# Edge-sum accumulation of the last part: PSUM evacuation on ScalarE and adds into `sums` on GpSimd, through staging space in the `pay` buffers

A Trainium2 kernel in raw Bass, reviewed for correctness before it was run.

## The reference

~~~python
import numpy as np
import jax
import jax.numpy as jnp
def _softmax(x, axis=-1):
    return jax.nn.softmax(x, axis=axis)
def _gelu(x):
    return jax.nn.gelu(x, approximate=True)
def _silu(x):
    return jax.nn.silu(x)
def _sigmoid(x):
    return jax.nn.sigmoid(x)
def _layernorm(x, axis=-1, eps=1e-05):
    m = jnp.mean(x, axis=axis, keepdims=True)
    v = jnp.var(x, axis=axis, keepdims=True)
    return (x - m) / jnp.sqrt(v + eps)
def _scatter_add(tgt, idx, src, axis=0):
    return tgt.at[idx].add(src)
def _segment_sum(src, seg, n):
    return jax.ops.segment_sum(src, seg, n)
kernel_name = 'mk_gnn_ffn_d1_gnn_r8_a1a64c'
def setup_inputs(seed: int=0):
    np.random.seed(seed)
    _w = jnp.asarray
    def _rec_inputs():
        import jax
        import jax.numpy as jnp
        _gk = jax.random.key(seed)
        x = -0.0003713 + 1 * jax.random.normal(jax.random.fold_in(_gk, 1), (12500, 256), jnp.float32)
        _s = jax.random.randint(jax.random.fold_in(_gk, 2), (100000,), 0, 12500, jnp.int32)
        _d = jax.random.randint(jax.random.fold_in(_gk, 3), (100000,), 0, 12500, jnp.int32)
        _loop = jnp.arange(12500, dtype=jnp.int32)
        src = jnp.concatenate([_s, _d, _loop])
        dst = jnp.concatenate([_d, _s, _loop])
        _o = jnp.argsort(dst, stable=True)
        src = src[_o]
        dst = dst[_o]
        edge_attr_32 = 0.000189758 + 1.00013 * jax.random.normal(jax.random.fold_in(_gk, 11), (212500, 32), jnp.float32)
        return (x, src, dst, edge_attr_32)
    x, src, dst, edge_attr_32 = _rec_inputs()
    def _L0_gnn_setup():
        import jax, jax.numpy as jnp
        import numpy as np
        N_NODES = 6250
        N_EDGES = 200000
        IN_CH = 256
        ADAPTER = 64
        EDGE_DIM = 32
        key = jax.random.key(seed)
        ks = jax.random.split(key, 12)
        s = lambda k, shape: jax.random.normal(k, shape, dtype=jnp.float32) * 0.05
        x = jax.random.normal(ks[0], (N_NODES, IN_CH), dtype=jnp.float32)
        edge_index = jax.random.randint(ks[1], (2, N_EDGES), 0, N_NODES, dtype=jnp.int64)
        edge_attr = jax.random.normal(ks[2], (N_EDGES, EDGE_DIM), dtype=jnp.float32)
        return {'x': x, 'edge_index': edge_index, 'edge_attr': edge_attr, 'W_down': s(ks[3], (ADAPTER, IN_CH)), 'b_down': jnp.zeros((ADAPTER,), jnp.float32), 'W_time': s(ks[4], (ADAPTER, EDGE_DIM)), 'b_time': jnp.zeros((ADAPTER,), jnp.float32), 'W_fusion': s(ks[5], (ADAPTER, 2 * ADAPTER)), 'b_fusion': jnp.zeros((ADAPTER,), jnp.float32), 'W_up': s(ks[6], (IN_CH, ADAPTER)), 'b_up': jnp.zeros((IN_CH,), jnp.float32)}
    _L0_gnn_all = _L0_gnn_setup()
    _L0_gnn_in = {k: v for k, v in _L0_gnn_all.items() if k in ('W_down', 'b_down', 'W_time', 'b_time', 'W_fusion', 'b_fusion', 'W_up', 'b_up')}
    del _L0_gnn_all
    def _L0_ffn_setup():
        import jax, jax.numpy as jnp
        import numpy as np
        B, A = (512, 8)
        IN, OUT = (256, 256)
        SH1, SH2 = (256, 128)
        EH1, EH2 = (128, 64)
        E, TOPK = (4, 2)
        def _shared_mlp(x, W1, b1, W2, b2, W3, b3):
            h = jax.nn.relu(x @ W1 + b1)
            h = jax.nn.relu(h @ W2 + b2)
            return h @ W3 + b3
        def _experts_mlp(x, eW1, eb1, eW2, eb2, eW3, eb3):
            h = jax.nn.relu(jnp.einsum('baf,efh->ebah', x, eW1) + eb1[:, None, None, :])
            h = jax.nn.relu(jnp.einsum('ebah,ehg->ebag', h, eW2) + eb2[:, None, None, :])
            o = jnp.einsum('ebag,ego->ebao', h, eW3) + eb3[:, None, None, :]
            return jnp.moveaxis(o, 0, -1)
        key = jax.random.key(seed)
        ks = jax.random.split(key, 16)
        s = 0.05
        return {'x': jax.random.normal(ks[0], (B, A, IN), jnp.float32), 'sW1': jax.random.normal(ks[1], (IN, SH1), jnp.float32) * s, 'sb1': jnp.zeros((SH1,), jnp.float32), 'sW2': jax.random.normal(ks[2], (SH1, SH2), jnp.float32) * s, 'sb2': jnp.zeros((SH2,), jnp.float32), 'sW3': jax.random.normal(ks[3], (SH2, OUT), jnp.float32) * s, 'sb3': jnp.zeros((OUT,), jnp.float32), 'eW1': jax.random.normal(ks[4], (E, IN, EH1), jnp.float32) * s, 'eb1': jnp.zeros((E, EH1), jnp.float32), 'eW2': jax.random.normal(ks[5], (E, EH1, EH2), jnp.float32) * s, 'eb2': jnp.zeros((E, EH2), jnp.float32), 'eW3': jax.random.normal(ks[6], (E, EH2, OUT), jnp.float32) * s, 'eb3': jnp.zeros((E, OUT), jnp.float32), 'gW': jax.random.normal(ks[7], (IN, E), jnp.float32) * s, 'gb': jnp.zeros((E,), jnp.float32)}
    _L0_ffn_all = _L0_ffn_setup()
    _L0_ffn_in = {k: v for k, v in _L0_ffn_all.items() if k in ('sW1', 'sb1', 'sW2', 'sb2', 'sW3', 'sb3', 'eW1', 'eb1', 'eW2', 'eb2', 'eW3', 'eb3', 'gW', 'gb')}
    del _L0_ffn_all
    return {'x': x, 'src': src, 'dst': dst, 'edge_attr_32': edge_attr_32, 'L0_gnn_W_down': _L0_gnn_in['W_down'], 'L0_gnn_b_down': _L0_gnn_in['b_down'], 'L0_gnn_W_time': _L0_gnn_in['W_time'], 'L0_gnn_b_time': _L0_gnn_in['b_time'], 'L0_gnn_W_fusion': _L0_gnn_in['W_fusion'], 'L0_gnn_b_fusion': _L0_gnn_in['b_fusion'], 'L0_gnn_W_up': _L0_gnn_in['W_up'], 'L0_gnn_b_up': _L0_gnn_in['b_up'], 'L0_ffn_sW1': _L0_ffn_in['sW1'], 'L0_ffn_sb1': _L0_ffn_in['sb1'], 'L0_ffn_sW2': _L0_ffn_in['sW2'], 'L0_ffn_sb2': _L0_ffn_in['sb2'], 'L0_ffn_sW3': _L0_ffn_in['sW3'], 'L0_ffn_sb3': _L0_ffn_in['sb3'], 'L0_ffn_eW1': _L0_ffn_in['eW1'], 'L0_ffn_eb1': _L0_ffn_in['eb1'], 'L0_ffn_eW2': _L0_ffn_in['eW2'], 'L0_ffn_eb2': _L0_ffn_in['eb2'], 'L0_ffn_eW3': _L0_ffn_in['eW3'], 'L0_ffn_eb3': _L0_ffn_in['eb3'], 'L0_ffn_gW': _L0_ffn_in['gW'], 'L0_ffn_gb': _L0_ffn_in['gb']}
def reference(x, src, dst, edge_attr_32, L0_gnn_W_down, L0_gnn_b_down, L0_gnn_W_time, L0_gnn_b_time, L0_gnn_W_fusion, L0_gnn_b_fusion, L0_gnn_W_up, L0_gnn_b_up, L0_ffn_sW1, L0_ffn_sb1, L0_ffn_sW2, L0_ffn_sb2, L0_ffn_sW3, L0_ffn_sb3, L0_ffn_eW1, L0_ffn_eb1, L0_ffn_eW2, L0_ffn_eb2, L0_ffn_eW3, L0_ffn_eb3, L0_ffn_gW, L0_ffn_gb):
    import jax
    import jax.numpy as jnp
    def _L0_gnn_ref(x, edge_index, edge_attr, W_down, b_down, W_time, b_time, W_fusion, b_fusion, W_up, b_up):
        import jax, jax.numpy as jnp
        import numpy as np
        N_NODES = 6250
        N_EDGES = 200000
        IN_CH = 256
        ADAPTER = 64
        EDGE_DIM = 32
        n = x.shape[0]
        node_feat = jax.nn.relu(x @ W_down.T + b_down)
        time_feat = jax.nn.relu(edge_attr @ W_time.T + b_time)
        src = edge_index[0]
        sums = jax.ops.segment_sum(time_feat, src, num_segments=n)
        counts = jax.ops.segment_sum(jnp.ones((time_feat.shape[0],), jnp.float32), src, num_segments=n)
        node_time_feat = sums / jnp.maximum(counts, 1.0)[:, None]
        combined = jnp.concatenate([node_feat, node_time_feat], axis=-1)
        fused = jax.nn.relu(combined @ W_fusion.T + b_fusion)
        out = fused @ W_up.T + b_up
        return x + out
    def _L0_ffn_ref(x, sW1, sb1, sW2, sb2, sW3, sb3, eW1, eb1, eW2, eb2, eW3, eb3, gW, gb):
        import jax, jax.numpy as jnp
        import numpy as np
        B, A = (512, 8)
        IN, OUT = (256, 256)
        SH1, SH2 = (256, 128)
        EH1, EH2 = (128, 64)
        E, TOPK = (4, 2)
        def _shared_mlp(x, W1, b1, W2, b2, W3, b3):
            h = jax.nn.relu(x @ W1 + b1)
            h = jax.nn.relu(h @ W2 + b2)
            return h @ W3 + b3
        def _experts_mlp(x, eW1, eb1, eW2, eb2, eW3, eb3):
            h = jax.nn.relu(jnp.einsum('baf,efh->ebah', x, eW1) + eb1[:, None, None, :])
            h = jax.nn.relu(jnp.einsum('ebah,ehg->ebag', h, eW2) + eb2[:, None, None, :])
            o = jnp.einsum('ebag,ego->ebao', h, eW3) + eb3[:, None, None, :]
            return jnp.moveaxis(o, 0, -1)
        all_out = _experts_mlp(x, eW1, eb1, eW2, eb2, eW3, eb3)
        shared = _shared_mlp(x, sW1, sb1, sW2, sb2, sW3, sb3)
        gates = jax.nn.softmax(x @ gW + gb, axis=-1)
        topv, topi = jax.lax.top_k(gates, TOPK)
        topw = jax.nn.softmax(topv, axis=-1)
        sel = jnp.take_along_axis(all_out, topi[:, :, None, :], axis=-1)
        gated = jnp.sum(sel * topw[:, :, None, :], axis=-1)
        return shared + gated
    edge_index = jnp.stack([src, dst])
    x = x + _L0_gnn_ref(_layernorm(x, axis=-1), edge_index, edge_attr_32, L0_gnn_W_down, L0_gnn_b_down, L0_gnn_W_time, L0_gnn_b_time, L0_gnn_W_fusion, L0_gnn_b_fusion, L0_gnn_W_up, L0_gnn_b_up)
    x = x + _L0_ffn_ref(_layernorm(x, axis=-1)[None], L0_ffn_sW1, L0_ffn_sb1, L0_ffn_sW2, L0_ffn_sb2, L0_ffn_sW3, L0_ffn_sb3, L0_ffn_eW1, L0_ffn_eb1, L0_ffn_eW2, L0_ffn_eb2, L0_ffn_eW3, L0_ffn_eb3, L0_ffn_gW, L0_ffn_gb)[0]
    return x
_drawn_inputs = setup_inputs
def setup_inputs(seed=0):
    import zlib
    import numpy as np
    out = dict(_drawn_inputs(seed))
    spreads = {'L0_gnn_b_down': (0.0, 2.0),
     'L0_gnn_b_time': (0.0, 2.0),
     'L0_gnn_b_fusion': (0.0, 0.46),
     'L0_gnn_b_up': (0.0, 0.1),
     'L0_ffn_sb1': (0.0, 0.789),
     'L0_ffn_sb2': (0.0, 0.377),
     'L0_ffn_sb3': (0.0, 0.1),
     'L0_ffn_eb1': (0.0, 2.0),
     'L0_ffn_eb2': (0.0, 0.8),
     'L0_ffn_eb3': (0.0, 0.1),
     'L0_ffn_gb': (0.0, 0.708)}
    factors = {'edge_attr_32': 8.0, 'L0_gnn_W_time': 8.0}
    for name, (base, spread) in spreads.items():
        noise = np.random.default_rng([zlib.crc32(name.encode()), seed]).standard_normal(out[name].shape)
        drawn = base * np.exp(spread * noise) if base else spread * noise
        out[name] = jnp.asarray(drawn.astype(out[name].dtype))
    for name, factor in factors.items():
        out[name] = (out[name] * factor).astype(out[name].dtype)
    return out
~~~

## The kernel before

This version passed the check below.

Parts that the change does not touch are left out, as marked.

~~~python
from contextlib import ExitStack
import concourse.bass as bass
import numpy as np
from concourse import mybir
P = 128
TILES_A_GROUP = 2
GROUPS_A_STEP = 4
GROUPS_A_SET = 104
SETS = 8
BLOCK = 3
NODES_A_BUCKET = 256
SETS_OF_SORT = (1, 1, 2, 2, 2)
def weight_columns(d, a, ed, sh1, sh2, e, h1, h2, out):
    k = d // P
    return {
        "wd": (P, (k, a)), "wt": (3 * ed + 1, (3 * a,)), "wf_node": (2 * a, (2 * a,)), "wf_time": (2 * a, (2 * a,)), "wu": (2 * a, (d,)), "b_u": (P, (d,)),
        "w1": (P, (k, sh1)), "we1": (P, (e, k, h1)), "w2": (P, (k, sh2)), "w3": (P, (out,)), "we2": (P, (e, h2)),
        "we3": (P, (e // 2, out)), "b3": (9 * (e + 1), (out,)), "b3_part": (9 * (e + 1), (3,)), "spread": (9 * (e + 1), (e // 2, P)), "wg": (P, (k, e)), "bg": (P, (e,)),
        "b_d": (2 * a, (1,)), "b_f": (2 * a, (1,)), "b_1": (P, (k,)), "b_2": (P, (1,)), "b_e1": (P, (e,)), "b_e2": (P, (e // 2,)),
    }
def gnn_ffn(nc, x, src_e, src_g, attr, weights, dims, out):
    f32r, f16, u16 = mybir.dt.float32r, mybir.dt.float16, mybir.dt.uint16
    f32, bf16, i32 = mybir.dt.float32, mybir.dt.bfloat16, mybir.dt.int32
    ALU, ACT, AX = mybir.AluOpType, mybir.ActivationFunctionType, mybir.AxisListType
    N, D = x.shape
    D, A, ED, SH1, SH2, E_, H1, H2, OUT = dims
    NT = -(-N // P)
    ET = src_e.shape[1]
    GT, GS, GP = TILES_A_GROUP, GROUPS_A_STEP, GROUPS_A_SET
    G = GT * P
    NGR = ET // GT
    TS = GT * GS
    NS = ET // TS
    SPS = GP // GS
    assert NGR == SETS * GP and NS == SETS * SPS
    HB = NODES_A_BUCKET // P
    NB = -(-NT // HB)
    SH = NODES_A_BUCKET.bit_length() - 1
    RG = (G + NB * (BLOCK - 1)) // BLOCK
    assert RG <= P and NB + 2 <= P
    SETS_OF_PART = (2, 2, 2, 2)
    NPARTS, NSORTS = len(SETS_OF_PART), len(SETS_OF_SORT)
# ... lines 43 to 47 left out
    CH, CL, CR = 128, 3, 1
    CSH = CH.bit_length() - 1
# ... lines 50 to 53 left out
    ONE, MID, LOW, LO, PW = A, A + 2, 2 * A + 2, 3 * A + 2, 3 * A + 4
    ROW = BLOCK * PW
    SW = A + 1
    BW = HB * SW
    Z = 16
    ENDS = CH // Z
    NSMALL = Z.bit_length() - 1
    NZ = NSMALL + ENDS
    N_ZERO_WRITES = NSMALL + ENDS // 2
    ZERO_ROWS = 64
    assert NB + CL - 1 <= ZERO_ROWS and ENDS % 2 == 0 and 2 * ZERO_ROWS == P
    ONES_AT = 3 * ED
    TN = 4
    NG = -(-NT // TN)
    K = D // P
    assert (A, D, H1, H2, E_, SH1, SH2, OUT) == (64, 256, 128, 64, 4, 256, 128, 256)
    EPS = 1e-5
    BIG = float(1 << 17)
    nt = [min(TN, NT - TN * g) for g in range(NG)]
    rows = [[min(P, N - (TN * g + t) * P) for t in range(nt[g])] for g in range(NG)]
    tables = [nc.dram_tensor(f"table{k}", (n * CH, ROW), bf16, kind="Internal").ap() for k, n in enumerate(n_ch)]
    fused_dram = nc.dram_tensor("fused_node", (NG * P, TN * P // 2), f32, kind="Internal").ap()
    x_ln = nc.dram_tensor("x_ln", (NG * P, TN * D), f32, kind="Internal").ap()
    with ExitStack() as ctx:
        def sb(name, shape, dt):
            return ctx.enter_context(nc.sbuf_tensor(name, shape, dt))
        def sem(name):
            return ctx.enter_context(nc.semaphore(name))
        NATTR, NPAY, NROWS, NDEST, NTB, NSLOT, NXA, NIB = 3, 3, 9, 4, 4, 3, 3, 4
        s_w, s_src, s_src_g, s_src_rest, s_zero_ends, s_ends_up = sem("s_w"), sem("s_src"), sem("s_src_g"), sem("s_src_rest"), sem("s_zero_ends"), sem("s_ends_up")
        s_attr = [sem(f"s_attr{i}") for i in range(NATTR)]
        s_scatter = [sem(f"s_scatter{i}") for i in range(NROWS)]
        s_fused_out = [sem(f"s_fused_out{i}") for i in range(2)]
        s_fused_in = [sem(f"s_fused_in{i}") for i in range(2)]
        s_table = [sem(f"s_table{i}") for i in range(NTB)]
        s_x = [sem(f"s_x_in{i}") for i in range(NXA)]
        s_xln = [sem(f"s_xln{i}") for i in range(2)]
        s_xln_in = [sem(f"s_xln_in{i}") for i in range(2)]
        s_out = [sem(f"s_out{i}") for i in range(2)]
        s_iota, s_zeros, s_const, s_narrow, s_attr_one, s_units = sem("s_iota"), sem("s_zeros"), sem("s_const"), sem("s_narrow"), sem("s_attr_one"), sem("s_units")
        s_hi, s_lo_all, s_keys, s_one = sem("s_hi"), sem("s_lo_all"), sem("s_keys"), sem("s_one")
        s_in_bucket, s_bucket_ps, s_size, s_size_ps = sem("s_in_bucket"), sem("s_bucket_ps"), sem("s_size"), sem("s_size_ps")
        s_sort, s_code_ps, s_codes = sem("s_sort"), sem("s_code_ps"), sem("s_codes")
        s_z, s_high, s_less_high, s_mid, s_less_mid, s_low, s_lo = (sem(f"s_{n}") for n in ("z", "high", "less_high", "mid", "less_mid", "low", "lo"))
        s_slot, s_begun, s_dest_ps, s_dest, s_moved, s_rows = (sem(f"s_{n}") for n in ("slot", "begun", "dest_ps", "dest", "moved", "rows"))
        s_b3, s_w1 = sem("s_b3"), sem("s_w1")
        s_hot, s_sum_ps, s_added = sem("s_hot"), sem("s_sum_ps"), sem("s_added")
        s_stat_a, s_mv_a, s_sd_a, s_rs_a = sem("s_stat_a"), sem("s_mv_a"), sem("s_sd_a"), sem("s_rs_a")
        s_xn_a, s_xs_a, s_xt_ps, s_xt_a = sem("s_xn_a"), sem("s_xs_a"), sem("s_xt_ps"), sem("s_xt_a")
        s_down, s_nf_a, s_fuse_a, s_fused_a = sem("s_down"), sem("s_nf_a"), sem("s_fuse_a"), sem("s_fused_a")
        s_minus_half, s_w5_zero, s_w5_one, s_xs_up, s_w5_rows = sem("s_minus_half"), sem("s_w5_zero"), sem("s_w5_one"), sem("s_xs_up"), sem("s_w5_rows")
        s_mean, s_ntf_ps, s_ntf_t, s_fuse_ps = sem("s_mean"), sem("s_ntf_ps"), sem("s_ntf_t"), sem("s_fuse_ps")
        s_pre, s_fused, s_up, s_x1 = sem("s_pre"), sem("s_fused"), sem("s_up"), sem("s_x1")
        s_stat, s_mv, s_var_eps, s_rs, s_xn = sem("s_stat"), sem("s_mv"), sem("s_var_eps"), sem("s_rs"), sem("s_xn")
        s_y_ps, s_yt, s_yt_top, s_yt_high, s_yt_low = sem("s_y_ps"), sem("s_yt"), sem("s_yt_top"), sem("s_yt_high"), sem("s_yt_low")
        s_gate_ps, s_logits, s_gm, s_ge, s_top = sem("s_gate_ps"), sem("s_logits"), sem("s_gm"), sem("s_ge"), sem("s_top")
        s_exp_gap, s_weigh, s_w5, s_w5_ps, s_w5_t = sem("s_exp_gap"), sem("s_weigh"), sem("s_w5"), sem("s_w5_ps"), sem("s_w5_t")
        s_hid_ps, s_hid, s_spread, s_mul = sem("s_hid_ps"), sem("s_hid"), sem("s_spread"), sem("s_mul")
        s_out_ps, s_o = sem("s_out_ps"), sem("s_o")
        w_all = sb("w_all", list(weights.shape), f32)
        views, at, starts = {}, 0, {}
        for name, (used, shape) in weight_columns(*dims).items():
            free = int(np.prod(shape))
            v = w_all[0:used, at:at + free]
            starts[name] = at
            at += free
            if len(shape) > 1:
                names = "abc"[:len(shape)]
# ... lines 122 to 134 left out
        HIGH_BITS = -(1 << 12)
        we3 = views["we3"]
        b3, b3_part = views["b3"], views["b3_part"]
        S = 9 * (E_ + 1)
# ... lines 139 to 156 left out
        SUMS = (NB + 1) * BW
# ... lines 158 to 162 left out
        ARENA = 31840
# ... lines 164 to 183 left out
        NGM, NCM = max(ng), max(n_ch)
        FIRST = parts[0][1] * TS
# ... lines 186 to 207 left out
        SM = max(SETS_OF_SORT)
# ... lines 209 to 214 left out
        TC = CL * CR * BLOCK
# ... lines 216 to 296 left out
        moved = ctx.enter_context(nc.psum_tensor("moved", [P, 4 * 512], f32))
        bank = [moved[:, 512 * i:512 * (i + 1)] for i in range(4)] + [ctx.enter_context(nc.psum_tensor(f"bank{i}", [P, 512], f32)) for i in range(4, 8)]
# ... lines 299 to 310 left out
        SIZE = {name: i + 1 for i, name in enumerate((
            "cnt", "halved", "n_blocks", "blocks_to", "rows_i", "chunks_i", "rows_f", "chunks", "first", "row0", "begin", "place", "placed", "started", "hop_f", "hop0", "hop1",
            "raised", "units_i", "odd", "units_f", "units", "unplaced", "zero_idx_small", "end", "zero_f", "zero_v", "zero_idx", "offs", "total", "half", "half_f", "load_rows"))}
        SIZE_PS = {name: i + 1 for i, name in enumerate(("begin", "hop", "offs"))}
        def size_no(k, name):
            return k * len(SIZE) + SIZE[name]
        def size_ps_no(k, name):
            return k * len(SIZE_PS) + SIZE_PS[name]
        STAGES = []
# ... lines 320 to 322 left out
        NST = len(STAGES)
        MIDDLE = ("split", "runs", "blocks", "places")
        SORT_STEPS = 2 * NST + len(MIDDLE) + 1
# ... lines 326 to 332 left out
        sort_windows = [None, (1, 20), (24, 46), (55, 98), (107, 150)]
        assert all(w is None or w[1] % 2 == 0 and w[1] + 2 * SETS_OF_SORT[b] < sort_cuts[b] * SPS for b, w in enumerate(sort_windows))
        sort_at, code_at = {}, {}
        for b in range(1, NSORTS):
# ... lines 337 to 345 left out
        NODE_STEPS = {"load": 0, "stats": 1, "root": 2, "inverse": 3, "normed": 4, "keep_x": 5, "transposes": 5, "evacuate": 5, "down": 6, "down_relu": 6, "fuse": 7, "keep": 7, "store": 8}
        PAIRED = ("down", "down_relu", "fuse", "keep", "store")
        assert NT % 2 == 0 and TN % 2 == 0 and 2 * A == P
        for a in range(NT):
            for name, k in NODE_STEPS.items():
                if name in PAIRED and a % 2 == 0:
                    continue
                node_at.setdefault(1 + 2 * a + k, []).append((a, name))
        bucket_at, sizes_at, ends_at = {}, {}, {}
        SIZE_CUTS = (0, 8, 13, 25, 29)
        size_steps = SIZE_CUTS[-1]
        at = 2
        for k in range(1, NPARTS):
            for b in range(NB):
                bucket_at.setdefault(at + b // 5, []).append((k, b))
            at += -(-NB // 5) + 1
            for i in range(len(SIZE_CUTS) - 1):
                sizes_at[at] = (k, i)
                at += 1
        assert at < parts[0][1]
        for k in range(NPARTS):
            first, last = parts[k][0] + 4, parts[k][1] - 2
            for r in range(N_ZERO_WRITES):
                ends_at.setdefault(first + r * (last - first) // N_ZERO_WRITES, []).append((k, r))
        ends_up_at = {parts[k][0] + 2: k for k in range(NPARTS)}
        b3_at = 4
        w1_pieces_at = {24 + 3 * c: c for c in range(W1_PIECES)}
        sum_first = [sum(loads[:k]) for k in range(NPARTS)]
        N_LOADS = sum(loads)
        LAST = NPARTS - 1
        turn_at = {}
        for k in range(LAST):
            start, stop = parts[k + 1][0] + 4, parts[k + 1][1] + 1
            n_turns = loads[k] + 2
            for i in range(n_turns):
                turn_at.setdefault(start + i * (stop - start) // n_turns, []).append((k, i - 1))
        last_turns = [(LAST, n) for n in range(-1, loads[LAST] + 1)]
        n_steps = max(NS + 2, max(node_at) + 1)
        ZB, SB, MB = 4, (5, 6), 7
        moved8 = moved[:].rearrange("p (s c) -> p s c", c=256)
        z = bank[ZB][:, :].rearrange("p (t a) -> p t a", a=A)
        dest_ps = bank[MB][:, 400:400 + GS]
        def part_of_pay(s, c0, n):
            return pay[s % NPAY][:, :, c0:c0 + n]
        def upper(s, c0, n):
            return pay[s % NPAY].bitcast(bf16)[:, :, 2 * c0 + 1:2 * (c0 + n):2]
        def scattered(n):
            return 16 * (n // NROWS + 1)
        def sum_bank(t, c):
            return bank[SB[t % 2]][:, c * BW:(c + 1) * BW]
        def bucket_tiles(k):
            return hi[:, parts[k][0] * TS:parts[k][1] * TS]
        BX, BO, BH, BS, BG = (0, 1), (2, 3), (4, 5), 6, 7
        U = {name: i for i, name in enumerate(("h1_0", "h1_1", "e1_0", "e1_1", "h2", "e1_2", "e2_0", "e1_3", "e2_1"))}
        TOP, WEIGH = 15, 9
# ... lines 401 to 410 left out
        def turn_loads(k, n):
            if n == -1:
                return range(min(NTB - 1, loads[k]))
            return range(n + NTB - 1, min(n + NTB, loads[k]))
        def sync_program(e):
            e.dma_start(src_i, src_e).then_inc(s_src, 16)
            e.dma_start(w_all[:], weights).then_inc(s_w, 16)
            def load_attr(n):
                if n >= NATTR:
                    e.wait_ge(s_z, n - NATTR + 1)
                e.dma_start(attr_in[n % NATTR][0:ONES_AT], attr[:, n, :, :]).then_inc(s_attr[n % NATTR], 16)
            row_reg = e.alloc_register("row")
            def load_table(k, n):
                t = sum_first[k] + n
                if n == 0:
                    e.wait_ge(s_size, size_no(k, "load_rows"))
                if t >= NTB:
                    e.wait_ge(s_sum_ps, CL * (t - NTB + 1))
                if n == 0:
                    for g in range(parts[k][1] * GS - NROWS, parts[k][1] * GS):
# ... lines 431 to 433 left out
                row = e.snap(row_reg, min_val=0, max_val=(loads[k] - 1) * CL * CH)
                e.dma_start(tab[t % NTB], tables[k][bass.ds(row, CL * CH), :].rearrange("(c p r) w -> p c r w", p=P, r=CR)).then_inc(s_table[t % NTB], 16)
            for n in range(NATTR):
                load_attr(n)
            for step in range(n_steps):
# ... lines 439 to 443 left out
                if step in ends_up_at:
                    k = ends_up_at[step]
                    e.wait_ge(s_size, size_no(k, "zero_idx"))
                    e.dma_start(zero_idx[k][ZERO_ROWS:2 * ZERO_ROWS, NSMALL:N_ZERO_WRITES], zero_idx[k][0:ZERO_ROWS, N_ZERO_WRITES:NZ]).then_inc(s_ends_up, 16)
                for a, name in node_at.get(step, []):
# ... lines 449 to 474 left out
            def landed_x1(g):
                return 2 * (g + 1)
            e.wait_ge(s_added, N_LOADS * CL)
            for a in range(NT - 2, NT):
                e.wait_ge(s_xln[a % 2], 16 * (a // 2 + 1))
# ... lines 480 to 495 left out
        def tensor_program(e):
            def count_bucket(k, b):
                i = k * NB + b
                e.wait_ge(s_in_bucket, i + 1)
                if b == 0 and k:
                    e.wait_ge(s_size, size_no(k - 1, "load_rows"))
                for j in range(GT):
                    mm = e.matmul(bank[SB[0]][:, 0:ng[k]], pick_bucket[:, P - 1 - b:2 * P - 1 - b], in_bucket[i % NIB][:, 0:ng[k], j], start=b == 0 and j == 0, stop=b == NB - 1 and j == GT - 1)
                mm.then_inc(s_bucket_ps, 1)
            def sizes(k, phase):
                ps = bank[SB[0]]
                if phase == 0:
                    e.wait_ge(s_size, size_no(k, "chunks"))
                    e.matmul(ps[:, 500:501], below[:], col_f[:, 1:2], start=True, stop=True)
                    e.matmul(ps[:, 0:ng[k]], below[:], n_blocks[:, 0:ng[k]], start=True, stop=True).then_inc(s_size_ps, 1)
                if phase == 1:
                    e.wait_ge(s_size, size_no(k, "placed"))
                    e.matmul(ps[:, 0:ng[k]], step_back[:], place[:, 0:ng[k]], start=True, stop=True).then_inc(s_size_ps, 1)
                if phase == 2:
                    e.wait_ge(s_size, size_no(k, "hop_f"))
                    e.wait_ge(s_size, size_no(k, "started"))
                    e.matmul(ps[0:1, 500:501], end_col[:], col_f[:, 2:3], start=True, stop=True)
                    e.matmul(ps[0:1, 0:n_ch[k]], ones_bf[0:NB + 1, 0:1], started[0:NB + 1, 0:n_ch[k]], start=True, stop=True).then_inc(s_size_ps, 1)
            def turn_codes(b, q):
                e.wait_ge(s_sort, sort_no(b + 1))
# ... lines 521 to 533 left out
            def move(s, a):
                n = GS * s + a
                if a == 0:
                    e.wait_ge(s_low, s + 1)
# ... lines 538 to 541 left out
                for h in range(BLOCK):
                    for j in range(GT):
                        t = GT * a + j
                        mm = e.matmul(moved8[:, 4 * (n % 2) + h, 0:PW], slot_hot[s % NSLOT][:, t, h * P:(h + 1) * P], upper(s, 0, PW)[:, t, :], start=j == 0, stop=j == GT - 1)
                mm.then_inc(s_moved, 1)
            def take_off(s, c0):
                return e.matmul(z, minus_ident[:], upper(s, c0, A), start=False, stop=True, skip_group_check=True)
            def find_rows(s):
                k = part_of[s]
                if s == parts[k][0]:
                    e.wait_ge(s_size, size_no(k, "hop1"))
                e.wait_ge(s_begun, s + 1)
                for a in range(GS):
                    for h in range(2):
                        mm = e.matmul(dest_ps[:, a:a + 1], begun[s % NSLOT][:, a, :], hop[k][:, GS * (s - parts[k][0]) + a, h:h + 1], start=h == 0, stop=h == 1)
                mm.then_inc(s_dest_ps, 1)
            def add_up(k, n, c):
                t = sum_first[k] + n
                e.wait_ge(s_hot, CL * t + c + 1)
                if t >= 2:
                    e.wait_ge(s_added, CL * (t - 1))
                else:
                    e.wait_ge(s_size, size_no(LAST, "load_rows"))
                ps = sum_bank(t, c)
                for v in range(HB):
                    for i in range(CR * BLOCK):
                        one_hot = hot[t % 2][:, c * CR * BLOCK + i, v * P:(v + 1) * P]
                        r, c0 = i // BLOCK, i % BLOCK * PW
                        for at, w in ((0, SW), (MID, A), (LOW, A)):
                            mm = e.matmul(ps[:, v * SW:v * SW + w], one_hot, tab[t % NTB][:, c, r, c0 + at:c0 + at + w], start=i == 0 and at == 0, stop=i == CR * BLOCK - 1 and at == LOW, skip_group_check=True)
                mm.then_inc(s_sum_ps, 1)
            e.wait_ge(s_const, 1)
            for b in range(NB):
                count_bucket(0, b)
            for phase in range(3):
# ... lines 577 to 581 left out
            for step in range(n_steps):
                s = step
                moving = 0 <= s - 1 < NS
                chunks = [(k, n, c) for k, n in turn_at.get(step, []) if 0 <= n < loads[k] for c in range(CL)]
                if moving:
                    move(s - 1, 0)
                if s < NS:
                    e.wait_ge(s_high, s + 1)
                    take_off(s, 0).then_inc(s_less_high, 1)
# ... lines 591 to 593 left out
                for k, n, c in chunks[:third]:
                    add_up(k, n, c)
                if s < NS:
                    e.wait_ge(s_mid, s + 1)
                    take_off(s, MID).then_inc(s_less_mid, 1)
                if moving:
                    move(s - 1, 2)
                if 0 < s < NS:
                    e.wait_ge(s_dest, s)
                    for a, done in node_at.get(step - 1, []):
# ... lines 604 to 741 left out
        def vector_program(e):
            def size_step(k, i):
                ps, n, m = bank[SB[0]], ng[k], n_ch[k]
                def sized(ins):
                    return ins.then_inc(s_size, 1)
                def after(name):
                    e.wait_ge(s_size, size_no(k, name))
                if i == 0:
                    e.wait_ge(s_bucket_ps, (k + 1) * NB)
                    sized(e.tensor_scalar(cnt_i[:, 0:n], ps[:, 0:n], float(BLOCK - 1), 171.0, ALU.add, ALU.mult))
                elif i == 1:
# ... lines 753 to 828 left out
                elif i == 25:
                    e.wait_ge(s_size_ps, size_ps_no(k, "offs"))
                    sized(e.tensor_scalar(offs[0:1, offs_at[k]:offs_at[k] + m], ps[0:1, 0:m], -1.0, float(BW), ALU.add, ALU.mult))
                    sized(e.tensor_scalar(tot_i[:], ps[0:1, 500:501], float(CL - 1), 171.0, ALU.add, ALU.mult))
# ... lines 833 to 851 left out
            def after_op():
                e.wait_ge(s_sort, sorted_ops[0])
            def exchange(stage, old, new, n):
                d, flip = STAGES[stage]
                o5 = old.rearrange("p (m t d) s -> p m t d s", t=2, d=d)
# ... lines 857 to 868 left out
            def sort_step(b, i):
# ... lines 870 to 920 left out
                else:
                    after_op()
                    op(e.tensor_tensor(v(t[0]), v(f[NST % 2]), b3d(idx_key, G, n), ALU.subtract))
                    assert sorted_ops[0] == sort_no(b + 1)
            regs = [e.alloc_register(f"column{i}") for i in range(CL)]
            PIECE = CR * BLOCK
            def begin_hot(k, n):
                t = sum_first[k] + n
                if t == 0:
                    e.wait_ge(s_const, 3)
                e.wait_ge(s_table[t % NTB], 16 * (t // NTB + 1))
                if t >= 2:
                    e.wait_ge(s_sum_ps, CL * (t - 1))
            def hot_piece(k, n, c):
                t = sum_first[k] + n
                lo_of = tab[t % NTB].rearrange("p c r (h w) -> p (c r h) w", h=BLOCK)[:, c * PIECE:(c + 1) * PIECE, LO:LO + 2]
                e.tensor_tensor(in_pairs(hot[t % 2][:, c * PIECE:(c + 1) * PIECE]), pairs(iota_lo, PIECE), each_pair(lo_of, NODES_A_BUCKET), ALU.is_equal).then_inc(s_hot, 1)
            def fetch_column(t, c):
                e.reg_load(regs[c], offs[0:1, t * CL + c:t * CL + c + 1])
            def begin_add(k, n):
                t = sum_first[k] + n
                if t == 0:
                    e.wait_ge(s_size, size_no(LAST, "load_rows"))
                    e.wait_ge(s_zeros, 2)
                    for c in range(CL):
                        fetch_column(t, c)
                e.wait_ge(s_sum_ps, CL * (t + 1))
            def add_chunk(k, n, c):
                t = sum_first[k] + n
                if CL * t + c:
                    e.wait_ge(s_added, CL * t + c)
                column = e.snap(regs[c], min_val=0, max_val=NB * BW)
                d = sums[:, bass.ds(column, BW)]
                e.tensor_tensor(d, d, sum_bank(t, c), ALU.add).then_inc(s_added, 1)
            def turn(k, n):
                adding, making = n >= 1, n + 1 < loads[k]
                if adding:
                    begin_add(k, n - 1)
                for c in range(CL):
                    if adding:
                        add_chunk(k, n - 1, c)
                    if making:
                        if c == 0:
                            begin_hot(k, n + 1)
                        hot_piece(k, n + 1, c)
                    if adding and sum_first[k] + n < N_LOADS:
                        fetch_column(sum_first[k] + n, c)
            e.wait_ge(s_iota, 1)
            e.tensor_scalar(below[:], iota_row[:], iota_col[:, 0:1], None, ALU.is_gt)
            e.tensor_scalar(ident[:], iota_row[:], iota_col[:, 0:1], None, ALU.is_equal).then_inc(s_narrow, 1)
            e.tensor_scalar(step_back[:], iota_row[:], -1.0, iota_col[:, 0:1], ALU.add, ALU.is_equal).then_inc(s_narrow, 1)
            e.memset(ones_bf[:], 1.0)
            e.memset(eps_col[:], EPS)
            e.memset(zeros_row, 0.0)
            e.memset(pick_bucket[:], 0.0).then_inc(s_narrow, 1)
            e.tensor_scalar(real_col[:], iota_col[:], float(NB), None, ALU.is_lt)
            e.tensor_scalar(end_col[:], iota_col[:], float(NB), None, ALU.is_equal)
            e.tensor_scalar(zeroed_col[:], iota_col[:], float(NB + CL - 1), None, ALU.is_lt)
            e.tensor_scalar(big_col[:], iota_col[:], float(NB), BIG, ALU.is_equal, ALU.mult)
            e.tensor_scalar(idx_key, idx_f, 1024.0, 1.0, ALU.mult, ALU.add)
            e.tensor_copy(idx_i, idx_f).then_inc(s_narrow, 1)
# ... lines 982 to 1004 left out
            for i in range(SORT_STEPS):
                sort_step(0, i)
                if i < NB:
                    count_bucket(0, i)
                if 1 <= i - NB <= size_steps:
                    size_step(0, i - NB - 1)
            for i in range(SORT_STEPS - NB - 1, size_steps):
                size_step(0, i)
            def one_hots(s):
                k = part_of[s]
                if s == parts[k][0]:
                    e.wait_ge(s_size, size_no(k, "begin"))
                if s >= NSLOT:
                    e.wait_ge(s_dest_ps, s - NSLOT + 1)
                begin4 = begin[k][:, GS * (s - parts[k][0]):GS * (s - parts[k][0] + 1), :]
                e.tensor_tensor(in_pairs(begun[s % NSLOT]), pairs(iota_16[:, 0:P], GS), each_pair(begin4, P), ALU.is_ge).then_inc(s_begun, 1)
                if s % SPS == 0:
                    e.wait_ge(s_codes, s // SPS + 1)
                if s == 0:
                    e.wait_ge(s_const, 2)
                if s >= NSLOT:
                    e.wait_ge(s_moved, GS * (s - NSLOT + 1))
                code8 = codes.rearrange("p g j u -> p (g j) u")[:, s * TS:(s + 1) * TS, :]
                e.tensor_tensor(in_pairs(slot_hot[s % NSLOT]), pairs(iota_16, TS), each_pair(code8, BLOCK * P), ALU.is_equal).then_inc(s_slot, 1)
            one_hots(0)
            for step in range(n_steps):
# ... lines 1031 to 1036 left out
                if step == 0:
# ... lines 1038 to 1041 left out
                    for b in range(1, NSORTS):
                        n, at = SETS_OF_SORT[b], sort_cuts[b] * G
                        e.tensor_tensor(keys[b], srcg_i[:, at:at + G * n].rearrange("p (g s) -> p g s", s=n), b3d(idx_i, G, n), ALU.add).then_inc(s_keys, 1)
                    e.wait_ge(s_hi, 4)
                    e.tensor_copy(hi[:, FIRST:], src_j[:, FIRST:]).then_inc(s_hi, 1)
# ... lines 1047 to 1106 left out
            def mean(g):
# ... lines 1108 to 1119 left out
                e.tensor_tensor(side, s3[:, :, 0:A].rearrange("p (h q) a -> p h q a", q=2), of_tile, ALU.mult).then_inc(s_mean, 1)
            e.wait_ge(s_added, N_LOADS * CL)
            e.memset(minus_half, -0.5).then_inc(s_minus_half, 1)
            e.tensor_scalar(w5_t, iota_row[:, 0:1].to_broadcast([P, TN * P]), 0.0, None, ALU.mult).then_inc(s_w5_rows, 1)
# ... lines 1124 to 1276 left out
        def scalar_program(e):
            def relu_z(s, c0):
                return e.activation(part_of_pay(s, c0, A), z, ACT.Relu)
            def keep_rows(n):
                e.wait_ge(s_moved, n + 1)
                if n >= NROWS:
                    e.wait_ge(s_scatter[n % NROWS], scattered(n - NROWS))
                e.activation(row_buf[n % NROWS], moved8[:, 4 * (n % 2):4 * (n % 2) + 3, 0:PW], ACT.Copy).then_inc(s_rows, 1)
            def keep_codes(b, q):
                q += sort_cuts[b]
# ... lines 1287 to 1296 left out
            def relu_high(s):
                e.wait_ge(s_z, s + 1)
                if s >= NPAY:
                    e.wait_ge(s_moved, GS * (s - NPAY + 1))
                relu_z(s, 0).then_inc(s_high, 1)
                e.activation(pay[s % NPAY][:, :, LO:LO + 2], b3d(lo[:, s * TS:(s + 1) * TS], TS, 2), ACT.Copy).then_inc(s_lo, 1)
            e.dma_start(srcg_i[:, 0:G], src_g[:, 0:G]).then_inc(s_src_g, 16)
            e.dma_start(srcg_i[:, G:], src_g[:, G:]).then_inc(s_src_rest, 16)
            e.wait_ge(s_iota, 1)
            e.activation(held[:], iota_col[:, 0:1].to_broadcast(list(held.shape)), ACT.Copy, scale=0.0).then_inc(s_zeros, 1)
            e.activation(sums[:], iota_col[:, 0:1].to_broadcast(list(sums.shape)), ACT.Copy, scale=0.0).then_inc(s_zeros, 1)
            e.wait_ge(s_hi, 3)
            e.activation(lo[:, 0:FIRST], src_i[:, 0:FIRST], ACT.Copy).then_inc(s_lo_all, 1)
            e.wait_ge(s_w, 16)
            e.wait_ge(s_lo_all, 1)
            e.wait_ge(s_one, NPAY)
            relu_high(0)
            for step in range(n_steps):
# ... lines 1315 to 1326 left out
                if moving:
                    keep_rows(GS * (s - 1) + 2)
                if s < NS:
                    keep_dest(s)
                for a, name in node_at.get(step, []):
# ... lines 1332 to 1344 left out
                    if name == "evacuate":
                        e.wait_ge(s_xt_ps, a + 1)
                        if a >= 2:
                            e.wait_ge(s_down, a // 2)
                        e.activation(xt_a[a % 2].rearrange("p k m -> p (k m)"), bank[MB][:, 0:K * P], ACT.Copy).then_inc(s_xt_a, 1)
                    if name == "down_relu":
                        e.wait_ge(s_down, a // 2 + 1)
# ... lines 1352 to 1358 left out
                            e.wait_ge(s_fused_out[j % 2], 32 * (j // 2))
                        e.activation(fused_a[j % 2], bank[MB][:, 256:384], ACT.Identity, bias=b_f).then_inc(s_fused_a, 1)
                if step in code_at:
                    keep_codes(*code_at[step])
                if step == 1:
                    e.wait_ge(s_hi, 6)
                    e.activation(lo[:, FIRST:], src_i[:, FIRST:], ACT.Copy).then_inc(s_lo_all, 1)
                if s + 1 < NS:
                    relu_high(s + 1)
                if moving:
                    keep_rows(GS * (s - 1) + 3)
            def relu(g, name, out_sb, bias):
                u = hid_no(g, name)
                e.wait_ge(s_hid_ps, u)
                e.activation(out_sb[:, 0:nt[g] * P], bank[BH[(u - 1) % 2]][:, 0:nt[g] * P], ACT.Relu, bias=bias).then_inc(s_hid, 1)
            e.wait_ge(s_added, N_LOADS * CL)
            for i in range(NG + 1):
                h, g = i - 1, i
                heavy, light = i > 0, i < NG
                if heavy:
                    relu(h, "h1_0", h1[:, 0, :], b_1[:, 0:1])
                    relu(h, "h1_1", h1[:, 1, :], b_1[:, 1:2])
                if light:
                    e.wait_ge(s_ntf_ps, g + 1)
                    if g:
                        e.wait_ge(s_fuse_ps, g)
                    e.activation(ntf_t, bank[BS][:, 0:2 * P], ACT.Copy).then_inc(s_ntf_t, 1)
                if heavy:
                    relu(h, "e1_0", e1[:, 0, :], b_e1[:, 0:1])
                if light:
                    e.wait_ge(s_pre, g + 1)
# ... lines 1390 to 1393 left out
                if heavy:
# ... lines 1395 to 1405 left out
                    if h == 0:
                        e.wait_ge(s_w5_rows, 1)
                    e.activation(w5_t[0:S, 0:n * P], bank[BG][0:S, 0:n * P], ACT.Copy).then_inc(s_w5_t, 1)
                    if h:
                        e.wait_ge(s_mul, 2 * h)
                    relu(h, "e2_0", e2r[:, 0, :], b_e2[:, 0:1])
                    relu(h, "e1_3", e1[:, 3, :], b_e1[:, 3:4])
                if light:
# ... lines 1414 to 1418 left out
                    for k in range(K):
                        e.activation(yt[:, k, 0:w], bank[BX[k]][:, 0:w], ACT.Copy).then_inc(s_yt, 1)
                if heavy:
                    relu(h, "e2_1", e2r[:, 1, :], b_e2[:, 1:2])
                if light:
                    if g:
                        e.wait_ge(s_hid_ps, hid_no(g - 1, "e1_3"))
                    for k in range(K):
                        e.wait_ge(s_yt_top, K * g + k + 1)
                        e.activation(yt_halves[0][:, k, 0:w], yt_top[:, k, 0:w], ACT.Copy).then_inc(s_yt_high, 1)
                    n = nt[g]
                    e.wait_ge(s_gm, 2 * g + 2)
                    e.activation(ge[:, 0:n, :], lg[:, 0:n, :], ACT.Exp).then_inc(s_ge, 1)
        def gpsimd_program(e):
# ... lines 1433 to 1441 left out
            ins.then_inc(s_units, 1)
            for i, q in enumerate(pay):
                if i:
                    e.wait_ge(s_one, i)
                e.memset(q[:, :, ONE:ONE + 1], 1.0)
                e.memset(q[:, :, ONE + 1:ONE + 2], 0.0).then_inc(s_one, 1)
            def zero_ends(k, r):
# ... lines 1449 to 1451 left out
                if r == 0:
                    if k == 0:
                        e.wait_ge(s_zeros, 1)
                    e.wait_ge(s_size, size_no(k, "zero_idx"))
                if r == NSMALL:
                    e.wait_ge(s_ends_up, 16 * (k + 1))
                e.indirect_dma_start(out=zrows, out_offset=bass.IndirectOffsetOnAxis(ap=zero_idx[k][rows_of, r:r + 1], axis=0),
                                     in_=zsrc[rows_of, 0:unit * ROW], in_offset=None, bounds_check=n_ch[k] * CH // unit - 1, oob_is_err=False).then_inc(s_zero_ends, 16)
            for step in range(n_steps):
                if 0 <= step - 1 < NS:
                    s = step - 1
                    k = part_of[s]
                    e.wait_ge(s_dest, s + 1)
                    for a in range(GS):
                        n = GS * s + a
                        e.wait_ge(s_rows, n + 1)
                        e.indirect_dma_start(out=tables[k], out_offset=bass.IndirectOffsetOnAxis(ap=dest[s % NDEST][:, a:a + 1], axis=0),
                                             in_=row_buf[n % NROWS].rearrange("p h w -> p (h w)"), in_offset=None, bounds_check=n_ch[k] * CH - 1, oob_is_err=False).then_inc(s_scatter[n % NROWS], 16)
                for k, r in ends_at.get(step, []):
                    zero_ends(k, r)
            def add_up_bias(g):
                e.wait_ge(s_xln_in[g % 2], 16 * (g // 2 + 1))
                xs_g = xs[g % 2][:, 0:nt[g], :]
                e.tensor_tensor(xs_g, xs_g, b3r(b_u, nt[g], D), ALU.add).then_inc(s_xs_up, 1)
            e.wait_ge(s_minus_half, 1)
            add_up_bias(0)
            for g in range(NG):
                n = nt[g]
                e.wait_ge(s_var_eps, g + 1)
                if g:
                    e.wait_ge(s_xn, g)
                e.tensor_tensor(rs[:, 0:n], var_eps[:, 0:n], minus_half[:, 0:n], ALU.pow).then_inc(s_rs, 1)
                if g + 1 < NG:
                    e.wait_ge(s_xn, g + 1)
                    add_up_bias(g + 1)
        with nc.Block() as block:
# ... lines 1488 to 1502 left out
def kernel(**inputs):
# ... lines 1504 to 1510 left out
    total = SETS * GROUPS_A_SET * group
    assert n < node_tiles * P and edges <= total
    src = np.full((total,), node_tiles * P - 1, np.int32)
    src[:edges] = a["src"]
# ... lines 1515 to 1539 left out
    parts = {
        "wd": by_partition(a[g + "W_down"].T), "wt": wt,
        "wf_node": wf_node.reshape(2 * down, 2 * down), "wf_time": wf_time.reshape(2 * down, 2 * down),
        "wu": np.tile(a[g + "W_up"].T, (2, 1)), "b_u": np.broadcast_to(a[g + "b_up"], (P, d)),
        "w1": by_partition(a[f + "sW1"]), "w2": by_partition(a[f + "sW2"]), "w3": a[f + "sW3"],
        "we1": ew1.reshape(e, -1, P, h1).transpose(2, 0, 1, 3), "we2": ew2.transpose(1, 0, 2),
        "we3": ew3.reshape(e // 2, 2 * h2, -1).transpose(1, 0, 2), "b3": np.tile(np.vstack([a[f + "eb3"], a[f + "sb3"][None]]), (9, 1)), "b3_part": b3_part, "spread": spread,
        "wg": by_partition(a[f + "gW"]), "bg": np.broadcast_to(a[f + "gb"], (P, e)),
        "b_d": np.tile(a[g + "b_down"], 2)[:, None], "b_f": np.tile(a[g + "b_fusion"], 2)[:, None],
# ... lines 1549 to 1565 left out
    for name, v in given:
        v = np.ascontiguousarray(v)
        arrays[f"in_{name}"] = v
        args.append(nc.dram_tensor(f"in_{name}", v.shape, mybir.dt.from_np(v.dtype), kind="ExternalInput").ap())
    args.append(nc.dram_tensor("out_rows", (n, d), mybir.dt.float32, kind="ExternalOutput").ap())
# ... lines 1571 to 1573 left out
~~~

## The change

After the step loop, VectorE used to build the last part's one-hot matrices and also add each PSUM chunk into `sums`. This version leaves only the one-hots on VectorE for that part. ScalarE copies each finished chunk from PSUM into one of six staging slots laid over `pay[0]` and `pay[1]`, which are idle once all rows have moved. GpSimd fetches the column offset and adds the slot into `sums`, and TensorE may reuse a PSUM bank as soon as its chunks are staged.

~~~diff
--- before.py
+++ after.py
@@ -96,9 +96,9 @@
         s_sort, s_code_ps, s_codes = sem("s_sort"), sem("s_code_ps"), sem("s_codes")
         s_z, s_high, s_less_high, s_mid, s_less_mid, s_low, s_lo = (sem(f"s_{n}") for n in ("z", "high", "less_high", "mid", "less_mid", "low", "lo"))
         s_slot, s_begun, s_dest_ps, s_dest, s_moved, s_rows = (sem(f"s_{n}") for n in ("slot", "begun", "dest_ps", "dest", "moved", "rows"))
         s_b3, s_w1 = sem("s_b3"), sem("s_w1")
-        s_hot, s_sum_ps, s_added = sem("s_hot"), sem("s_sum_ps"), sem("s_added")
+        s_hot, s_sum_ps, s_added, s_staged = sem("s_hot"), sem("s_sum_ps"), sem("s_added"), sem("s_staged")
         s_stat_a, s_mv_a, s_sd_a, s_rs_a = sem("s_stat_a"), sem("s_mv_a"), sem("s_sd_a"), sem("s_rs_a")
         s_xn_a, s_xs_a, s_xt_ps, s_xt_a = sem("s_xn_a"), sem("s_xs_a"), sem("s_xt_ps"), sem("s_xt_a")
         s_down, s_nf_a, s_fuse_a, s_fused_a = sem("s_down"), sem("s_nf_a"), sem("s_fuse_a"), sem("s_fused_a")
         s_minus_half, s_w5_zero, s_w5_one, s_xs_up, s_w5_rows = sem("s_minus_half"), sem("s_w5_zero"), sem("s_w5_one"), sem("s_xs_up"), sem("s_w5_rows")
@@ -372,8 +372,11 @@
         w1_pieces_at = {24 + 3 * c: c for c in range(W1_PIECES)}
         sum_first = [sum(loads[:k]) for k in range(NPARTS)]
         N_LOADS = sum(loads)
         LAST = NPARTS - 1
+        TAIL = sum_first[LAST]
+        NSTAGE = 2 * CL
+        stage = [pay[i // CL].rearrange("p t w -> p (t w)")[:, i % CL * BW:(i % CL + 1) * BW] for i in range(NSTAGE)]
         turn_at = {}
         for k in range(LAST):
             start, stop = parts[k + 1][0] + 4, parts[k + 1][1] + 1
             n_turns = loads[k] + 2
@@ -557,9 +560,11 @@
                 mm.then_inc(s_dest_ps, 1)
             def add_up(k, n, c):
                 t = sum_first[k] + n
                 e.wait_ge(s_hot, CL * t + c + 1)
-                if t >= 2:
+                if t >= TAIL + 2:
+                    e.wait_ge(s_staged, CL * (t - 1 - TAIL))
+                elif t >= 2:
                     e.wait_ge(s_added, CL * (t - 1))
                 else:
                     e.wait_ge(s_size, size_no(LAST, "load_rows"))
                 ps = sum_bank(t, c)
@@ -952,9 +957,9 @@
                 column = e.snap(regs[c], min_val=0, max_val=NB * BW)
                 d = sums[:, bass.ds(column, BW)]
                 e.tensor_tensor(d, d, sum_bank(t, c), ALU.add).then_inc(s_added, 1)
             def turn(k, n):
-                adding, making = n >= 1, n + 1 < loads[k]
+                adding, making = n >= 1 and k < LAST, n + 1 < loads[k]
                 if adding:
                     begin_add(k, n - 1)
                 for c in range(CL):
                     if adding:
@@ -962,9 +967,9 @@
                     if making:
                         if c == 0:
                             begin_hot(k, n + 1)
                         hot_piece(k, n + 1, c)
-                    if adding and sum_first[k] + n < N_LOADS:
+                    if adding and sum_first[k] + n < TAIL:
                         fetch_column(sum_first[k] + n, c)
             e.wait_ge(s_iota, 1)
             e.tensor_scalar(below[:], iota_row[:], iota_col[:, 0:1], None, ALU.is_gt)
             e.tensor_scalar(ident[:], iota_row[:], iota_col[:, 0:1], None, ALU.is_equal).then_inc(s_narrow, 1)
@@ -1370,8 +1375,15 @@
             def relu(g, name, out_sb, bias):
                 u = hid_no(g, name)
                 e.wait_ge(s_hid_ps, u)
                 e.activation(out_sb[:, 0:nt[g] * P], bank[BH[(u - 1) % 2]][:, 0:nt[g] * P], ACT.Relu, bias=bias).then_inc(s_hid, 1)
+            e.wait_ge(s_moved, GS * NS)
+            for j in range(CL * loads[LAST]):
+                t, c = TAIL + j // CL, j % CL
+                e.wait_ge(s_sum_ps, CL * (t + 1))
+                if j >= NSTAGE:
+                    e.wait_ge(s_added, CL * TAIL + j - NSTAGE + 1)
+                e.activation(stage[j % NSTAGE], sum_bank(t, c), ACT.Copy).then_inc(s_staged, 1)
             e.wait_ge(s_added, N_LOADS * CL)
             for i in range(NG + 1):
                 h, g = i - 1, i
                 heavy, light = i > 0, i < NG
@@ -1468,8 +1480,18 @@
                         e.indirect_dma_start(out=tables[k], out_offset=bass.IndirectOffsetOnAxis(ap=dest[s % NDEST][:, a:a + 1], axis=0),
                                              in_=row_buf[n % NROWS].rearrange("p h w -> p (h w)"), in_offset=None, bounds_check=n_ch[k] * CH - 1, oob_is_err=False).then_inc(s_scatter[n % NROWS], 16)
                 for k, r in ends_at.get(step, []):
                     zero_ends(k, r)
+            columns = [e.alloc_register(f"tail_column{i}") for i in range(CL)]
+            e.wait_ge(s_size, size_no(LAST, "load_rows"))
+            for j in range(CL * loads[LAST]):
+                at = CL * TAIL + j
+                e.reg_load(columns[j % CL], offs[0:1, at:at + 1])
+                e.wait_ge(s_staged, j + 1)
+                e.wait_ge(s_added, at)
+                column = e.snap(columns[j % CL], min_val=0, max_val=NB * BW)
+                d = sums[:, bass.ds(column, BW)]
+                e.tensor_tensor(d, d, stage[j % NSTAGE], ALU.add).then_inc(s_added, 1)
             def add_up_bias(g):
                 e.wait_ge(s_xln_in[g % 2], 16 * (g // 2 + 1))
                 xs_g = xs[g % 2][:, 0:nt[g], :]
                 e.tensor_tensor(xs_g, xs_g, b3r(b_u, nt[g], D), ALU.add).then_inc(s_xs_up, 1)
~~~

## The check

The check is the build for the chip, then a run in the instruction-level simulator with its race detector on. The run must end, and the outputs must be finite and agree with the reference within bounds. The ways it can end:

A. it passes
B. a data race: two accesses to the same memory (SBUF, PSUM or DRAM) that nothing orders, a PSUM bank conflict among them
C. a semaphore race: a wait that different increments can meet, or an increment or clear that is not ordered with a wait and can change what the wait sees
D. deadlock or hang: instructions wait on each other for ever, whether the build finds the cycle, the simulator stops, or the run times out
E. NaN or inf turns up in an output or on the way
F. wrong values: finite, but they differ from the reference by more than the check allows
G. a read of memory that was never written or still holds another tile's data, or an access out of bounds
H. the build refuses the kernel: no space, an operand or instruction that the hardware rules do not allow, or a check of the builder such as low-precision accumulation
I. the chip stops the program with an error

## The review, before the run

**Staging space over `pay`.**
- A `pay` buffer holds TS·PW = 8·196 = 1568 words per partition. Three slots of BW = 130 need 390, so slots 0–2 fit in `pay[0]` and 3–5 in `pay[1]`.
- The old readers are TensorE's `move` and `take_off`. The old writers feed `s_high`, `s_mid`, `s_low` and `s_lo`, and `move` waits on `s_low` and `s_lo`.
- `e.wait_ge(s_moved, GS * NS)` is the full count of moves, so every earlier access has finished before slot 0 is written.
- The startup memsets of `pay` are ordered through `s_one`.

**Slot reuse.** Copy j ≥ 6 waits for `CL * TAIL + j - NSTAGE + 1`, which means adds 0..j−6 are done. That is the slot's last reader. GpSimd reads slot j after `s_staged >= j + 1`.

**PSUM banks 5 and 6.**
- ScalarE reads load t only after `s_sum_ps >= CL * (t + 1)`, when all three chunks are complete.
- TensorE's next write to that bank is load t+2, which waits for `CL * (t + 1 - TAIL)` staged chunks, exactly through load t.
- At the seam, loads TAIL and TAIL+1 still wait on `s_added` at CL·(TAIL−1) and CL·TAIL. VectorE supplies both counts.
- ScalarE reading load TAIL and VectorE reading load TAIL−1 use opposite banks.

**`s_added` with two producers.** This deserves the least trust.
- VectorE makes increments 1..CL·TAIL. Its last add comes from `turn(LAST-1, loads[LAST-1])`, inside the step loop.
- GpSimd's add j first waits for `s_added >= CL * TAIL + j`, so its increments follow all of VectorE's and are serial among themselves.
- Each value is therefore reached by one known increment. TensorE's wait for CL·TAIL may run while GpSimd is already counting past it, which is harmless for a monotone wait.
- The final count is CL·TAIL + CL·loads[LAST] = CL·N_LOADS, which the second phase expects.

**`sums`.** ScalarE's zeroing precedes VectorE's adds through `s_zeros`. VectorE's adds precede GpSimd's through `s_added`, and `mean` follows the full count. Each GpSimd add stays on its own partitions and also waits for the previous add.

**Column registers.** `offs` index CL·TAIL + j matches the old `t * CL + c`. The wait on `load_rows` of LAST follows the `offs` write. `columns[j % CL]` is reloaded when adds through j−2 are known complete, so add j−3 no longer needs it. VectorE's prefetch now stops at TAIL and omits no column that it uses.

**One-hots and tables.** `turn(LAST, n)` still makes every piece. `hot` and `tab` reuse is governed by `s_sum_ps`, which is unchanged.

**Deadlock.** GpSimd enters the tail after all scatters are issued. ScalarE enters after its last `keep_rows`. Staging needs sums, sums two loads later need staging, and staging six chunks later needs adds. Within a load the order is one-hots, sums, staging, adds, and every other dependency points to an earlier chunk, so there is no cycle.

**Second-phase reuse of the arena.** The visible SyncE, VectorE and ScalarE entry waits still require all N_LOADS·CL adds, and GpSimd waits on `s_minus_half`, which VectorE raises after that. The final add implies staging, matmuls and the last one-hot. That one-hot comes after all of VectorE's loop work, so the ordering once carried by VectorE's own increment survives transitively. Some arena layout and second-phase TensorE lines are not shown.

**Legality and numerics.**
- GpSimd touches only SBUF, which meets the Trainium skill's PSUM page rule that it has no PSUM access.
- The Copy is PSUM to SBUF and appears to be fp32 throughout, and the order of additions is unchanged.
- Each slot is fully written before it is read, so no NaN fill is exposed.
- The flattening of `pay` needs a contiguous view. Its allocation is not shown, but the uses fit a plain [P, TS, PW] layout.
- One more semaphore fits on the visible count.

Chances: A 87, B 4, C 3, D 2, E 0.5, F 1, G 0.5, H 1.5, I 0.5.
Forecast: A

## The result

The version passed the check. It also gave the right result on a Trainium2 chip.

## An earlier try

An earlier version of this change failed with a data race:

~~~text
PsumBankConflict: PSUM bank conflict (core 0): Activation READ(bank5) and the earlier PE WRITE(bank5) both use PSUM bank 5, partitions 0-31, and nothing orders them: the earlier instruction is PE instruction #21565 and engine Activation is only synchronized with PE instructions through #21543. Two engines may not access one 2048-byte PSUM bank within the same 32-partition quadrant at the same time, reads included and whether or not their bytes overlap (here partitions 0-127 on PE and 0-127 on Activation): the bank is one single-ported RAM per partition and the hardware does not arbitrate. On trn2 the NEFF runs to completion and NRT reports TRAINIUM_NC_ERROR_TYPE_PSUM_COLLISION (NRT_EXEC_COMPLETED_WITH_ERR, code 1004), a colliding read can return corrupted data and a colliding Activation or DVE write is mostly dropped; measured for every pairing of a PE write, an Activation read or write and a DVE read or write in one block, clean across quadrants and across banks. Order the two with a semaphore wait, or put them on different banks. (neuron-cc's scheduler fences such pairs, in a pass concourse does not run; Tile serializes the accesses to each PSUM bank.)
[cut]
~~~

From that version to this one:

~~~diff
--- before.py
+++ after.py
@@ -1373,19 +1373,19 @@
                 if moving:
                     keep_rows(GS * (s - 1) + 3)
             def relu(g, name, out_sb, bias):
                 u = hid_no(g, name)
                 e.wait_ge(s_hid_ps, u)
                 e.activation(out_sb[:, 0:nt[g] * P], bank[BH[(u - 1) % 2]][:, 0:nt[g] * P], ACT.Relu, bias=bias).then_inc(s_hid, 1)
             e.wait_ge(s_moved, GS * NS)
             for j in range(CL * loads[LAST]):
                 t, c = TAIL + j // CL, j % CL
-                e.wait_ge(s_sum_ps, CL * t + c + 1)
+                e.wait_ge(s_sum_ps, CL * (t + 1))
                 if j >= NSTAGE:
                     e.wait_ge(s_added, CL * TAIL + j - NSTAGE + 1)
                 e.activation(stage[j % NSTAGE], sum_bank(t, c), ACT.Copy).then_inc(s_staged, 1)
             e.wait_ge(s_added, N_LOADS * CL)
             for i in range(NG + 1):
                 h, g = i - 1, i
                 heavy, light = i > 0, i < NG
                 if heavy:
                     relu(h, "h1_0", h1[:, 0, :], b_1[:, 0:1])
~~~

## Which parts matter

Each of these was run through the same check:

- the change without its part at lines 561 to 561 (from `if t >= 2:`) of the kernel before: passed the check
- the change without its part at lines 1374 to 1472 (from `e.wait_ge(s_added, N_LOADS * CL)`) of the kernel before: deadlocked ("DeadlockException: Deadlock detected! / simulate(): machine quiescent with 43 timeline(s) still parked — deadlock: /   core 0 I-30410: parked on DeviceAcquire { device: Engine { engine: PE, component: WAIT_STAGE }, role: OTHER, parts: DeviceParts { mask: 65535, mode: 0 } }")

## Why

**The bank rule decides.** The three chunks of a load share one PSUM bank: `sum_bank(t, c)` is `bank[SB[t % 2]][:, c * BW:(c + 1) * BW]`. With BW = 130 they take columns 0–129, 130–259 and 260–389. ScalarE reads them only after `e.wait_ge(s_sum_ps, CL * (t + 1))`, when TensorE has finished all three.

The earlier try waited for `CL * t + c + 1`, the chunk being read and no more. TensorE could still be writing a later chunk of the same bank. The tool reported "Activation READ(bank5) and the earlier PE WRITE(bank5)" with nothing ordering them, and said that overlap of bytes does not matter. Bank 5 is `SB[0]`, which serves even loads; the message does not show which load it was. The kernel before already used the full count, in VectorE's `begin_add`.

**Giving the bank back.** Load t reuses the bank of load t−2. From TAIL+2 on, TensorE waits for `CL * (t - 1 - TAIL)` copies, which covers every copy of the tail's loads through t−2. Loads TAIL and TAIL+1 follow loads that VectorE still adds, so they keep the `s_added` wait.

Without the new `s_staged` branch the kernel also passed. An add in the tail waits for `s_staged >= j + 1`, so a count of adds through load t−2 implies those copies are done. The branch therefore lets TensorE go on earlier; correctness does not need it.

**The new producers are needed.** In the other run the ScalarE and GpSimd loops were removed while `adding` stayed off for the last part. In code order, TensorE reaches `add_up` of load TAIL+2 (if the last part has that many loads) and waits on `s_staged`. No instruction raises that semaphore any more. ScalarE leaves its step loop and waits for `N_LOADS * CL` adds, while the adds stop at `CL * TAIL`. This is a lost producer, not a cycle. The message shows an instruction parked on PE's wait stage but does not print which wait holds it up.

**One semaphore, two producers.** VectorE raises `s_added` to CL·TAIL. GpSimd's add j first takes `e.wait_ge(s_added, at)` with `at = CL * TAIL + j`. The two streams cannot interleave, and successive adds into `sums` are ordered even where their column ranges overlap. Dropping this wait was not run. VectorE's adds have a second path: copy 0 needs load TAIL's matmuls, and these need one-hots that VectorE issues after its last add. Between one GpSimd add and the next, no other printed wait orders the two.

**Staging space.** A `pay` buffer has 8·196 = 1568 words per partition and three slots need 390. There are 8·26 = 208 steps, so the last, step 207, uses `pay[0]`, where slot 0 lies. `e.wait_ge(s_moved, GS * NS)` covers its last reader. Later waits may imply the same order, since sums of the last part depend on its rows having been moved; removing this one alone was not run.

**Slot reuse.** From j = 6 on, copy j waits for `CL * TAIL + j - NSTAGE + 1` adds, so add j−6 has read the slot. A bound one lower would let ScalarE overwrite a slot that GpSimd may still be reading (not run).

**Not settled.** No run shows the speed, the value of `loads[LAST]`, or which of the `s_moved`, slot and `at` waits could be dropped alone.

## On a chip

The result states that this version was also right on a Trainium2 chip, so the functional question is answered for that run. The Trainium skill's PSUM page says the hardware does not arbitrate a bank, so a collision depends on timing; freedom from one rests on the waits in the code, not on a single clean run. Neither pass shows whether moving the adds to GpSimd is faster.

## The review in hindsight

The forecast was right. The deciding step was "ScalarE reads load t only after `s_sum_ps >= CL * (t + 1)`, when all three chunks are complete". That is the one line by which the failing earlier try differs from this version.

The review checked the other direction as well, showing that TensorE's wait covers all copies of load t−2, and it treated the seam at TAIL and TAIL+1 separately. Its deadlock argument listed staging as something later sums need; the run without the ScalarE and GpSimd loops bears out that those producers are needed.

One weakness, visible with the earlier try in hand, is the ranking. It gave least trust to `s_added` with its two producers, while the PSUM wait is where a natural slip did fail. It also did not say why all three chunks must be complete: a wait for one chunk looks sufficient by bytes and is too weak by bank. `sum_bank`, which puts all three chunks in one bank, shows this before any run.

## What to carry to other kernels

When PSUM evacuation moves to another engine, count what shares the bank and wait for the last write to that bank, not for the piece being read. Check the return direction the same way: the writer's wait must cover every read of the bank's previous contents. When work is taken from one engine, find every semaphore its new producers must raise, because a consumer left without a producer parks for ever. Where each link of a chain waits for the completion of the one before, a wait on a later link also covers the earlier links; check whether a shorter wait is there only to release a buffer sooner.
